# A change to a kernel

A Trainium2 kernel in Tile. Each change is traced through the code before it is run; then its result is given, and at the end why.

## The inputs

From the reference program:

~~~python
kernel_name = 'mk_conv_attn_hybrid_d2_conv_nchw128_f0ea8f'
~~~

The reference program's inputs, by name, type and shape:

~~~text
x: float32 [4, 128, 64, 64]
L0_conv_w_off: float32 [18, 128, 3, 3]
L0_conv_b_off: float32 [18]
L0_conv_w_mask: float32 [9, 128, 3, 3]
L0_conv_b_mask: float32 [9]
L0_conv_weight: float32 [128, 128, 3, 3]
L0_conv_bias: float32 [128]
L1_attn_rx_theta: float32 [8]
L1_attn_ry_theta: float32 [8]
L1_attn_w_comb: float32 [128, 128]
L1_attn_b_comb: float32 [128]
L1_attn_w1: float32 [512, 8]
L1_attn_b1: float32 [512]
L1_attn_w2: float32 [128, 512]
L1_attn_b2: float32 [128]
L1_attn_g1: float32 [128]
L1_attn_beta1: float32 [128]
L1_attn_g2: float32 [128]
L1_attn_beta2: float32 [128]
L1_ffn_router_w: float32 [128, 8]
L1_ffn_router_b: float32 [8]
L1_ffn_expert_w: float32 [8, 128, 128]
L1_ffn_expert_b: float32 [8, 128]
~~~

## The kernel

This version passes the check below. Parts that the changes do not touch are left out, as marked.

~~~python
import math
from contextlib import ExitStack
import concourse.bass as bass
import concourse.tile as tile
from concourse import mybir
from concourse.masks import make_identity
from concourse._compat import with_exitstack
F32 = mybir.dt.float32
I32 = mybir.dt.int32
F32R = mybir.dt.float32r
AF = mybir.ActivationFunctionType
ALU = mybir.AluOpType
AX = mybir.AxisListType
PE = mybir.EngineType.PE
DVE = mybir.EngineType.DVE
PSUM = bass.MemoryType.PSUM
DRAM = bass.MemoryType.DRAM
P = 128
C = 128
HH = 64
WW = 64
NPOS = HH * WW
NBLK = NPOS // P
CH = 512
NCH = NPOS // CH
KK = 9
HEADS = 16
HD = 8
NGRP = 4
FFN = 512
NE = 8
TW = WW + 3
LO = -2.0
HI = HH + 0.5
ROUND = 12582912.0
LAG = 2
NKT = 8
NP2 = 8
NF2 = 9
QW = 12
QG = 4 * QW
QR = HEADS * QW + 24
PI2_A = 6.28125
PI2_B = 2.0 * math.pi - PI2_A
SIN = (-0.1666666596354223, 0.00833324210801853, -0.00019822735835019672, 2.6347445557912756e-06)
class Beside:
    STEP = 1.82
    RATE = 0.37
    LATE = 0.30
    def __init__(self):
        self.now = self.credit = self.dve = self.pool = self.bank = 0.0
        self.lock = None
        self.rate = self.RATE
        self.queue = []
    def add(self, name, gen, rank):
        job = dict(name=name, gen=gen, rank=rank, ready=self.now, need=None)
        if self._next(job):
            self.queue.append(job)
            self.queue.sort(key=lambda j: j["rank"])
    def _next(self, job):
        job["need"] = next(job["gen"], None)
        return job["need"] is not None
    def _run(self, job):
        pe, dve, lat, hold, _ = job["need"]
        end = self.now
        if pe:
            end = self.now + 0.45 + pe
            self.credit -= pe
        if dve:
# ... lines 70 to 79 left out
    def _fits(self, job, backlog):
        pe, dve, lat, hold, after = job["need"]
        if max(job["ready"], after) > self.now + 0.3 or self.dve - self.now > backlog:
            return False
        return not pe or hold is None or not (
            self.lock not in (None, job) or (self.lock is None and self.bank > self.now + 0.4)
        )
    def step(self, backlog):
        self.now += self.STEP
        self.credit = min(self.credit + self.rate, self.RATE)
        for fills, limit in ((False, min(0.8, backlog)), (True, backlog), (False, backlog)):
            for _ in range(1 if fills else 8):
                job = next(
                    (j for j in self.queue
                     if (j["need"][0] > 0) == fills and self._fits(j, limit)), None
                )
                if job is None or (fills and self.credit - job["need"][0] < -self.LATE):
                    break
                self._run(job)
    def rank(self, name, rank):
        for j in self.queue:
            if j["name"] == name:
                j["rank"] = rank
        self.queue.sort(key=lambda j: j["rank"])
    def has(self, name):
        return any(j["name"] == name for j in self.queue)
    def force(self, name):
        job = next(j for j in self.queue if j["name"] == name)
        if self.lock not in (None, job):
            job = self.lock
        pe, dve, lat, hold, after = job["need"]
        self.now = max(self.now, job["ready"], after, self.dve - 2.0, self.bank if pe else 0.0)
        self.credit = 0.0
        self._run(job)
    def gathered(self):
        self.pool = max(self.pool, self.now + 1.0) + 5.2
        return self.pool + 6.0
    def powered(self):
        self.pool = max(self.pool, self.dve + 0.2) + 1.1
        self.floor = self.pool + 0.3
    def drain(self, name=None):
        while True:
            left = [j for j in self.queue if name is None or j["name"] == name]
            if not left:
                return
            job = left[0] if left[0]["need"][3] is None else self.lock or left[0]
            self._run(job)
FREE = -1.0
def need(pe=0.0, dve=0.0, lat=0.0, hold=False, after=0.0):
    return pe, dve, lat, hold, after
def ve(n, ops=1):
    return ops * (0.17 + n / 960.0)
MM256 = 0.44
MM128 = 0.23
def tr(n):
    return 0.13 + 0.115 * n
# ... lines 136 to 158 left out
):
    nc = tc.nc
    NB = x.shape[0]
    xf = x.rearrange("b c h w -> b c (h w)")
    of = out.rearrange("b c h w -> b c (h w)")
    cpool = ctx.enter_context(tc.tile_pool(name="const", bufs=1))
    big = ctx.enter_context(tc.tile_pool(name="big", bufs=1))
    work = ctx.enter_context(tc.tile_pool(name="work", bufs=2))
    dram = ctx.enter_context(tc.tile_pool(name="table", bufs=1, space=DRAM))
    ps_s = ctx.enter_context(tc.tile_pool(name="ps_s", bufs=3, space=PSUM))
    ps_a = ctx.enter_context(tc.tile_pool(name="ps_a", bufs=1, space=PSUM))
    ps_m = ctx.enter_context(tc.tile_pool(name="ps_m", bufs=1, space=PSUM))
    beside = Beside()
    prepared = {}
    progress = {}
    alone = []
    def misc(name):
        if alone:
            return ps_s.tile([P, 2, 512], F32, tag="sc", name=name)[:, 0, :]
        return ps_m.tile([P, 512], F32, tag="misc", name=name)
    def by_columns(dst, lhsT, rhs, start, stop):
        for c in range(0, P, 32):
            nc.tensor.matmul(
                dst[c : c + 32], lhsT=lhsT[:, c : c + 32], rhs=rhs, start=start, stop=stop
            )
    ident = cpool.tile([P, P], F32, name="ident")
    make_identity(nc, ident)
    expo = cpool.tile([P, 4], F32, name="expo")
    nc.vector.memset(expo, -0.5)
    def load(ap, shape, name):
        t = cpool.tile(shape, F32, name=name)
        nc.scalar.dma_start(out=t, in_=ap)
        return t
    def load_bc(ap, n, name):
        t = cpool.tile([P, n], F32, name=name)
        nc.scalar.dma_start(out=t, in_=ap.to_broadcast([P, n]))
        return t
    gm = load(gmean, [P, P], "gm")
    wom_sb = cpool.tile([P, KK, 32], F32, name="wom_sb")
    nc.vector.memset(wom_sb, 0.0)
    nc.scalar.dma_start(out=wom_sb[:, :, :27], in_=wom)
    bom_sb = cpool.tile([P, 1], F32, name="bom_sb")
# ... lines 201 to 211 left out
    vec_sb = cpool.tile([P, 6, C], F32, name="vec_sb")
# ... lines 213 to 215 left out
    rw_sb = cpool.tile([P, 32], F32, name="rw_sb")
    nc.vector.memset(rw_sb, 0.0)
    nc.scalar.dma_start(out=rw_sb[:, :NE], in_=rw)
    rb_sb = load_bc(rb, NE, "rb_sb")
    ew_sb = load(ew, [P, NE, C], "ew_sb")
    eb_sb = load(eb, [NE, C], "eb_sb")
    w1_4 = work.tile([32, FFN], F32, tag="f2", name="w1_4", bufs=NF2)
    for i in range(4):
        nc.scalar.dma_start(out=w1_4[HD * i : HD * (i + 1), :], in_=w1)
    is_lo = cpool.tile([32, 1], F32, name="is_lo")
    is_hi = cpool.tile([32, 1], F32, name="is_hi")
# ... lines 227 to 229 left out
    w1_h = work.tile([32, FFN], F32R, tag="f2", name="w1_h", bufs=NF2)
    w1_x = cpool.tile([32, FFN], F32R, name="w1_x")
# ... lines 232 to 235 left out
    down = cpool.tile([P, NE], F32, name="down")
    for e in range(NE):
        nc.vector.memset(down[:, e : e + 1], float(NE - e))
    def cosine(dst, a, n, r, cost):
        nc.vector.tensor_scalar(n, a, 1.0 / (2.0 * math.pi), ROUND, ALU.mult, ALU.add)
        nc.vector.tensor_scalar(n, n, ROUND, None, ALU.subtract)
        yield need(dve=2 * cost)
        for part in (PI2_A, PI2_B):
            nc.vector.scalar_tensor_tensor(a, n, -part, a, ALU.mult, ALU.add)
        yield need(dve=3 * cost)
        nc.vector.tensor_scalar(n, a, -1.0, -math.pi / 2.0, ALU.mult, ALU.add)
        nc.vector.scalar_tensor_tensor(a, a, -math.pi / 2.0, n, ALU.add, ALU.max)
        yield need(dve=2 * cost)
        nc.vector.tensor_tensor(n, a, a, ALU.mult)
        nc.vector.tensor_scalar(r, n, -SIN[-1], None, ALU.mult)
        yield need(dve=(len(SIN) - 1) * cost)
        for c in SIN[-2::-1]:
            nc.vector.scalar_tensor_tensor(r, r, -c, n, ALU.add, ALU.mult)
        yield need(dve=cost)
        nc.vector.scalar_tensor_tensor(dst, r, -1.0, a, ALU.add, ALU.mult)
    def rsqrt(dst, var, eps, n, tag):
        t = work.tile([P, n], F32, tag=tag, name=tag)
        nc.vector.tensor_scalar(t, var, eps, None, ALU.add)
        nc.gpsimd.tensor_tensor(dst, t, expo[:, :n], ALU.pow)
        beside.powered()
    cry = cpool.tile([P, HD], F32, name="cry")
    cry_n = cpool.tile([P, HD], F32, name="cry_n")
    cry_r = cpool.tile([P, HD], F32, name="cry_r")
    for _ in cosine(cry, ry_sb, cry_n, cry_r, 0.0):
        pass
    NFX = 2
    fxs = []
    for i in range(NFX):
        t = big.tile([P, 4, QR], F32, name=f"fx{i}")
        nc.gpsimd.memset(t, 0.0)
        h = t[:, :, : HEADS * QW].rearrange("p j (h d) -> p j h d", d=QW)
        nc.gpsimd.memset(h[:, :, :, HD : HD + 1], 1.0)
        fxs.append((t, h))
    NTAB = 2
    tabs = []
    zero = work.tile([TW, 2, 4 * C], F32, tag="t4", name="zero")
    nc.vector.memset(zero, 0.0)
    for i in range(NTAB):
        t = dram.tile([TW * TW, 4 * C], F32, name=f"tab{i}")
        tv = t.rearrange("(y x) c -> y x c", x=TW)
        for s in (0, TW - 2):
            nc.sync.dma_start(out=tv[s : s + 2].rearrange("y x c -> x y c"), in_=zero)
            nc.sync.dma_start(out=tv[2 : TW - 2, s : s + 2, :], in_=zero[: TW - 4])
        tabs.append(t)
    def parked(shape, name, n=2):
        return [
            [dram.tile(shape, F32, name=f"{name}{i}_{c}") for c in range(NCH)] for i in range(n)
        ]
    x2d = parked([P, 4, C], "x2d", NB)
    fqd = parked([P, 4, QR], "fqd")
    kTd = parked([P * NGRP, CH], "kTd")
    qTd = parked([P * NGRP, CH], "qTd")
    xtd = parked([P, 4, C], "xtd", NB)
    atd = parked([NGRP, P, CH], "atd", NB)
    etd = [[dram.tile([P, 4, 4 * P], F32, name=f"etd{g}_{i}") for i in range(4)] for g in range(NGRP)]
    def group_norm(b, xc, got):
        st = work.tile([P, 8, 6], F32, tag="gn_st", name=f"gn_st{b}")
        for i in range(8):
            yield need(dve=ve(512))
            nc.vector.bn_stats(st[:, i, :], xc[:, 512 * i : 512 * (i + 1)])
        yield need(dve=0.3, lat=0.3)
        mv = work.tile([P, 2], F32, tag="gn_mv", name=f"gn_mv{b}")
        nc.vector.bn_aggr(mv, st)
        yield need(pe=0.31, dve=0.4, lat=0.3)
        pm = misc(f"gn_pm{b}")
        nc.tensor.matmul(pm[:, 0:1], lhsT=gm, rhs=mv[:, 0:1], start=True, stop=True)
        mg = work.tile([P, 1], F32, tag="gn_mg", name=f"gn_mg{b}")
        nc.vector.tensor_copy(mg, pm[:, 0:1])
        d = work.tile([P, 1], F32, tag="gn_d", name=f"gn_d{b}")
        nc.vector.tensor_tensor(d, mv[:, 0:1], mg, ALU.subtract)
        nc.vector.scalar_tensor_tensor(d, d, d, mv[:, 1:2], ALU.mult, ALU.add)
        yield need(pe=0.31, dve=0.2, lat=0.2)
        pv = misc(f"gn_pv{b}")
        nc.tensor.matmul(pv[:, 0:1], lhsT=gm, rhs=d, start=True, stop=True)
        rs = work.tile([P, 1], F32, tag="gn_rs", name=f"gn_rs{b}")
        rsqrt(rs, pv[:, 0:1], 1e-5, 1, "gn_t")
        got.extend((mg, rs))
    def corner_table(b, xc, mg, rs, tab):
        tv = tab.rearrange("(y x) (k c) -> y x k c", x=TW, c=C)
        for ch in range(NBLK // 8):
            yield need(dve=ve(1024), lat=0.3)
            part = xc[:, 1024 * ch : 1024 * (ch + 1)]
            nc.vector.tensor_scalar(part, part, mg, rs, ALU.subtract, ALU.mult)
            tok = work.tile([P, 8, C], F32, tag="t4", name=f"tok{b}_{ch}")
            for i in range(0, 8, 4):
                yield need(pe=tr(4), dve=ve(512), lat=FREE)
                pt = misc(f"tok_ps{b}_{ch}_{i}")
                for n in range(4):
                    j = 8 * ch + i + n
                    nc.tensor.transpose(
                        pt[:, C * n : C * (n + 1)], xc[:, P * j : P * (j + 1)], ident
                    )
                nc.vector.tensor_copy(
                    tok[:, i : i + 4, :], pt.rearrange("p (i c) -> p i c", c=C)
                )
            for par in range(2):
                for k in range(4):
                    y0 = 16 * ch + par + 2 - k // 2
                    x0 = 2 - k % 2
                    nc.sync.dma_start(
                        out=tv[y0 : y0 + 15 : 2, x0 : x0 + WW, k, :].rearrange("y x c -> x y c"),
                        in_=tok[WW * par : WW * (par + 1)],
                    )
    def offsets(b, xn, idx, wt):
        xn3 = xn.rearrange("p (h w) -> p h w", w=WW)
        HB = NBLK // 2
        for half in range(2):
            blk = slice(HB * half, HB * (half + 1))
            def temp(name, n):
                return work.tile([P, HB, n], F32, tag="p2", name=f"{name}{b}_{half}", bufs=NP2)
            for n, k in enumerate((4, 0, 1, 2, 3, 5, 6, 7, 8)):
                for top in range(0, 8, 4):
                    last = n == KK - 1 and top == 4
                    yield need(pe=MM256, dve=ve(512) if last else 0.0, lat=0.2 if last else FREE, hold=not last)
# ... lines 355 to 368 left out
            oc = work.tile([P, 512], F32, tag="p2", name=f"oc{b}_{half}", bufs=NP2)
# ... lines 370 to 384 left out
            p = om[:, :, 0:18]
            nc.vector.tensor_tensor(p, p, grid_sb[:, blk, :], ALU.add)
            nc.vector.tensor_scalar(p, p, LO, HI, ALU.max, ALU.min)
            yield need(dve=ve(288, 3))
            fl, up, ix = temp("fl", 18), temp("up", 18), temp("ix", KK)
            nc.vector.tensor_scalar(fl, p, ROUND, None, ALU.add)
            nc.vector.tensor_scalar(fl, fl, ROUND, None, ALU.subtract)
            nc.vector.tensor_tensor(up, fl, p, ALU.is_gt)
            yield need(dve=ve(288, 2))
            nc.vector.tensor_tensor(fl, fl, up, ALU.subtract)
            nc.vector.tensor_tensor(p, p, fl, ALU.subtract)
            yield need(dve=ve(144, 3) + 0.6)
            def of_axis(t, a):
                return t.rearrange("p j (k a) -> p j k a", a=2)[:, :, :, a]
            nc.vector.tensor_scalar(mk, mk, 1.0, None, ALU.add)
            nc.vector.reciprocal(mk, mk)
            nc.vector.tensor_scalar(
                ix, of_axis(fl, 0), float(TW), 2.0 * TW + 2.0, ALU.mult, ALU.add
            )
            nc.vector.tensor_tensor(idx[:, blk, :], ix, of_axis(fl, 1), ALU.add)
            yield need(dve=ve(288))
            nc.vector.tensor_scalar(up, p, -1.0, 1.0, ALU.mult, ALU.add)
            for dy in range(2):
                yield need(dve=ve(144, 3), lat=0.2)
                nc.vector.tensor_tensor(ix, of_axis(p if dy else up, 0), mk, ALU.mult)
                for dx in range(2):
                    nc.vector.tensor_tensor(
                        wt[:, blk, :, 2 * dy + dx], ix, of_axis(p if dx else up, 1), ALU.mult
                    )
    def deform(b, tab, idx, wt):
        AHEAD = 3
        units = [(j, kg) for j in range(NBLK) for kg in range(3)]
        def gather(j, kg):
            v = work.tile([P, 3, 4 * C], F32, tag="v", name=f"v{b}_{j}_{kg}", bufs=AHEAD + 1)
            for k in range(3):
                kk = 3 * kg + k
                nc.gpsimd.indirect_dma_start(
                    out=v[:, k, :], out_offset=None, in_=tab,
                    in_offset=bass.IndirectOffsetOnAxis(ap=idx[:, j, kk : kk + 1], axis=0),
                )
            return v, beside.gathered()
        def weigh(v, landed, j, kg):
            v4 = v.rearrange("p k (q c) -> p (k q) c", c=C)
            w12 = wt[:, j, 3 * kg : 3 * kg + 3, :].rearrange("p k q -> p (k q)")
            yield need(dve=ve(1536), after=landed)
            nc.vector.tensor_tensor(v4, v4, w12[:, :, None].to_broadcast([P, 12, C]), ALU.mult)
            yield need(dve=ve(768) + ve(384))
            nc.vector.tensor_tensor(v[:, :, : 2 * C], v[:, :, : 2 * C], v[:, :, 2 * C :], ALU.add)
            nc.vector.tensor_tensor(v[:, :, :C], v[:, :, :C], v[:, :, C : 2 * C], ALU.add)
        ahead = [gather(*units[n]) for n in range(AHEAD)]
        yield from weigh(*ahead[0], *units[0])
        for n, (j, kg) in enumerate(units):
            progress[b] = 0.1 + 0.9 * n / len(units)
            if n + AHEAD < len(units):
                ahead.append(gather(*units[n + AHEAD]))
            if n + 1 < len(units):
                yield from weigh(*ahead[1], *units[n + 1])
            v, _ = ahead.pop(0)
            ch, i = divmod(j, 4)
            if i == 0 and kg == 0:
                sT = big.tile([P, KK, CH], F32, tag="xs", name=f"sT{b}_{ch}")
                xr = work.tile([P, CH], F32, tag="p2", name=f"xr{b}_{ch}", bufs=NP2)
                nc.sync.dma_start(out=xr, in_=xf[b, :, CH * ch : CH * (ch + 1)])
            yield need(pe=tr(3), dve=ve(384), lat=FREE)
            pt = misc(f"sT_ps{b}_{j}_{kg}")
            for k in range(3):
                nc.tensor.transpose(pt[:, P * k : P * (k + 1)], v[:, k, :C], ident)
            nc.vector.tensor_copy(
                sT[:, 3 * kg : 3 * kg + 3, P * i : P * (i + 1)],
                pt[:, : 3 * P].rearrange("p (k c) -> p k c", c=P),
            )
            if i < 3 or kg < 2:
                continue
            for k in range(KK):
                for hf in range(2):
                    last = k == KK - 1 and hf == 1
                    yield need(pe=MM256, dve=ve(512) if last else 0.0, lat=0.2 if last else FREE, hold=not last)
                    if k == 0 and hf == 0:
                        po = misc(f"conv_ps{b}_{ch}")
                    by_columns(
                        po[:, 256 * hf : 256 * (hf + 1)], wconv_sb[:, k, :],
                        sT[:, k, 256 * hf : 256 * (hf + 1)], k == 0 and hf == 0, last,
                    )
            nc.vector.scalar_tensor_tensor(xr, po, bconv_sb, xr, ALU.add, ALU.add)
# ... lines 469 to 472 left out
            x2 = work.tile([P, 4, C], F32, tag="p2", name=f"x2_{b}_{ch}", bufs=NP2)
            nc.vector.tensor_copy(x2, pt.rearrange("p (i c) -> p i c", c=C))
            nc.sync.dma_start(out=x2d[b][ch], in_=x2)
            mean = work.tile([P, 4], F32, tag="lt_m", name=f"mean{b}_{ch}")
            rstd = work.tile([P, 4], F32, tag="lt_r", name=f"rstd{b}_{ch}")
            yield from layer_norm_stats(x2, mean, rstd, "lt")
            yield from features(b, ch, x2, mean, rstd)
            prepared[b, ch] = beside.dve + 7.0
    def layer_norm_stats(src, mean, rstd, tag):
        mv = work.tile([P, 4, 2], F32, tag=f"{tag}_mv", name=f"{tag}_mv")
        for i in range(4):
            if i % 2 == 0:
                yield need(dve=2 * (ve(128) + 0.15))
            st = work.tile([P, 6], F32, tag=f"{tag}_st", name=f"{tag}_st", bufs=4)
            nc.vector.bn_stats(st, src[:, i, :])
            nc.vector.bn_aggr(mv[:, i, :], st)
        yield need(dve=0.2, lat=0.2)
        nc.vector.tensor_copy(mean, mv[:, :, 0])
        rsqrt(rstd, mv[:, :, 1], 1e-5, 4, f"{tag}_t")
    def normalized(dst, src, mean, rstd):
        for i in range(4):
            nc.vector.tensor_scalar(
                dst[:, i, :], src[:, i, :], mean[:, i : i + 1], rstd[:, i : i + 1],
                ALU.subtract, ALU.mult,
            )
    def features(b, ch, x2, mean, rstd):
        def temp(name, shape=(P, 4 * C), dt=F32):
            return work.tile(list(shape), dt, tag="p2", name=f"{name}{b}_{ch}", bufs=NP2)
        fx, f4 = fxs[ch % NFX]
        xt, a, n, r = temp("xt"), temp("ra"), temp("rn"), temp("rr")
        yield need(dve=ve(128, 4))
        normalized(xt.rearrange("p (i c) -> p i c", c=C), x2, mean, rstd)
        nc.sync.dma_start(out=xtd[b][ch].rearrange("p i c -> p (i c)"), in_=xt)
        yield need(dve=ve(512, 2))
        a8 = a.rearrange("p (h d) -> p h d", d=HD)
        x8 = xt.rearrange("p (h d) -> p h d", d=HD)
        nc.vector.tensor_tensor(a8, x8, rx_sb[:, None, :].to_broadcast([P, 64, HD]), ALU.add)
        yield from cosine(a, a, n, r, ve(512))
        c8 = a.rearrange("p (j h d) -> p j h d", j=4, d=HD)
        q8 = n.rearrange("p (j h d) -> p j h d", j=4, d=HD)
        yield need(dve=ve(64, 7))
# ... lines 514 to 516 left out
        yield need(dve=ve(64, 7), lat=0.2)
# ... lines 518 to 522 left out
        yield need(pe=tr(4), dve=ve(512, 2))
# ... lines 524 to 535 left out
    def prepare(b):
        xs = big.tile([P, KK, CH], F32, tag="xs", name=f"xc{b}")
# ... lines 538 to 543 left out
        yield need(lat=8.0)
        got = []
        yield from group_norm(b, xc, got)
        yield from corner_table(b, xc, *got, tab)
        idx = work.tile([P, NBLK, KK], I32, tag="idx", name=f"idx{b}", bufs=1)
        wt = work.tile([P, NBLK, KK, 4], F32, tag="wt", name=f"wt{b}", bufs=1)
        yield from offsets(b, xc, idx, wt)
        yield from deform(b, tab, idx, wt)
    def bc4(v):
        return v[:, None, :].to_broadcast([P, 4, C])
    def temp2(name, shape=(P, 4, C)):
        return work.tile(list(shape), F32, tag="f2", name=name, bufs=NF2)
    def transposed(src, tag, got):
        yield need(pe=tr(4), dve=ve(512), lat=0.2)
        pt = misc(f"{tag}_ps")
        for i in range(4):
            nc.tensor.transpose(pt[:, P * i : P * (i + 1)], src[:, i, :], ident)
        t = temp2(f"{tag}T", (P, 512))
        nc.vector.tensor_copy(t, pt)
        got.append(t)
    def attention_out(b, ch, r, aT, a4):
        sums = a4.rearrange("p i c -> p (i c)")
        yield need(dve=ve(512))
# ... lines 567 to 571 left out
        yield need(dve=ve(512), lat=0.2)
        nc.vector.tensor_tensor(aT, aT, sums, ALU.mult)
        for i in range(4):
# ... lines 575 to 578 left out
            by_columns(
                po[:, C * i : C * (i + 1)], aT[:, P * i : P * (i + 1)], wcomb_sb, True, True
            )
        nc.vector.tensor_tensor(r, r, po.rearrange("p (i c) -> p i c", c=C), ALU.add)
        m = work.tile([P, 4], F32, tag="ln_m", name=f"m1{b}_{ch}")
        rs = work.tile([P, 4], F32, tag="ln_r", name=f"r1{b}_{ch}")
        yield from layer_norm_stats(r, m, rs, "ln")
        yield need(dve=ve(128, 4))
        normalized(a4, r, m, rs)
        yield need(dve=ve(512, 2), lat=0.2)
        nc.vector.tensor_tensor(a4, a4, bc4(g1), ALU.mult)
        nc.vector.tensor_tensor(a4, a4, bc4(beta1), ALU.add)
    def feed_forward(b, ch, x4, a4):
        z3 = [
            work.tile([P, 4, HD], F32, tag=f"zf{k}", name=f"zf{k}{b}_{ch}") for k in range(3)
        ]
        zf = z3[0]
        yield need(dve=3 * ve(32))
        nc.vector.tensor_copy(zf, a4[:, :, :HD])
        yield from cosine(zf, *z3, ve(32))
        zx = work.tile([P, 4, 4, HD], F32, tag="zx", name=f"zx{b}_{ch}")
        yield need(dve=ve(32, 4), lat=0.2)
        nc.vector.tensor_tensor(zf, zf, cry[:, None, :].to_broadcast([P, 4, HD]), ALU.mult)
        nc.vector.tensor_copy(zx[:, :, 0, :].bitcast(F32R), zf)
        nc.vector.tensor_tensor(zx[:, :, 2, :].bitcast(F32R), zf, zx[:, :, 0, :], ALU.subtract)
        nc.vector.tensor_copy(zx[:, :, 1::2, :], zx[:, :, 0::2, :])
        yield need(pe=tr(4), dve=ve(512), lat=0.2)
        pz = misc(f"z_ps{b}_{ch}")
        for i in range(4):
            nc.tensor.transpose(
                pz[:32, P * i : P * (i + 1)], zx[:, i].rearrange("p l d -> p (l d)"), ident
            )
        zT = work.tile([32, 512], F32R, tag="zT", name=f"zT{b}_{ch}", bufs=1)
        nc.vector.tensor_copy(zT, pz[:32, :])
        hT = []
        for f in range(FFN // P):
            yield need(pe=0.43, dve=ve(512), lat=FREE if f < 3 else 0.2)
            ph = misc(f"h_ps{b}_{ch}_{f}")
            nc.tensor.matmul(ph, lhsT=w1_x[:, P * f : P * (f + 1)], rhs=zT, start=True, stop=True)
            h = temp2(f"h{b}_{ch}_{f}", (P, 512))
            nc.vector.tensor_scalar(h, ph, b1_sb[:, f : f + 1], 0.0, ALU.add, ALU.max)
            hT.append(h)
        yield need(dve=ve(512))
        nc.vector.tensor_tensor(a4, a4, bc4(b2), ALU.add)
        for i in range(4):
            for f in range(FFN // P):
                if f % 2 == 0:
                    last = i == 3 and f == 2
                    yield need(pe=2 * MM128, dve=ve(512) if last else 0.0, lat=0.0 if last else FREE, hold=not last)
                if i == 0 and f == 0:
                    pf = misc(f"f_ps{b}_{ch}")
                by_columns(
                    pf[:, C * i : C * (i + 1)], hT[f][:, P * i : P * (i + 1)], w2_sb[:, f, :],
                    f == 0, f == FFN // P - 1,
                )
        nc.vector.tensor_tensor(a4, a4, pf.rearrange("p (i c) -> p i c", c=C), ALU.add)
        m = work.tile([P, 4], F32, tag="ln_m", name=f"m2{b}_{ch}")
        rs = work.tile([P, 4], F32, tag="ln_r", name=f"r2{b}_{ch}")
        yield from layer_norm_stats(a4, m, rs, "ln")
        yield need(dve=ve(128, 4))
        normalized(a4, a4, m, rs)
        yield need(dve=ve(512, 2))
        nc.vector.tensor_tensor(a4, a4, bc4(g2), ALU.mult)
        nc.vector.tensor_tensor(a4, a4, bc4(beta2), ALU.add)
        yield need(dve=ve(512))
        nc.vector.tensor_tensor(x4, x4, a4, ALU.add)
    def experts(b, ch, x4):
        m = work.tile([P, 4], F32, tag="ln_m", name=f"m3{b}_{ch}")
        rs = work.tile([P, 4], F32, tag="ln_r", name=f"r3{b}_{ch}")
        yield from layer_norm_stats(x4, m, rs, "ln")
        yield need(dve=ve(128, 4), lat=0.2)
        u = temp2(f"u{b}_{ch}")
        normalized(u, x4, m, rs)
        got = []
        yield from transposed(u, f"u{b}_{ch}", got)
        uT = got.pop()
        def small(name, n=NE):
            return work.tile([P, 4, n] if n > 1 else [P, 4], F32, tag=name, name=f"{name}{b}_{ch}")
        def bcx(t):
            return t[:, :, None].to_broadcast([P, 4, NE])
        lg, ex, eq, gt = small("lg"), small("ex"), small("eq"), small("gt")
        mx, sm = small("mx", 1), small("sm", 1)
        down4 = down[:, None, :].to_broadcast([P, 4, NE])
        yield need(pe=MM128, dve=ve(128), lat=0.2)
        pl = misc(f"l_ps{b}_{ch}")
        for i in range(4):
            nc.tensor.matmul(
                pl[32 * i : 32 * (i + 1), :P], lhsT=rw_sb, rhs=uT[:, P * i : P * (i + 1)],
                start=True, stop=True,
            )
        lT = work.tile([P, P], F32, tag="lT", name=f"lT{b}_{ch}", bufs=1)
        nc.vector.tensor_copy(lT, pl[:, :P])
        yield need(pe=tr(1), dve=ve(32, 3), lat=2.0)
        pt = misc(f"lt_ps{b}_{ch}")
        nc.tensor.transpose(pt[:, :P], lT, ident)
        nc.vector.tensor_tensor(
            lg, pt[:, :P].rearrange("p (i e) -> p i e", e=32)[:, :, :NE],
            rb_sb[:, None, :].to_broadcast([P, 4, NE]), ALU.add,
        )
        nc.vector.tensor_reduce(mx, lg, AX.X, ALU.max)
        nc.vector.tensor_tensor(lg, lg, bcx(mx), ALU.subtract)
        nc.scalar.activation(ex, lg, AF.Exp)
        for rnd in range(2):
            yield need(dve=ve(32, 7), lat=0.2)
            nc.vector.tensor_reduce(mx, ex, AX.X, ALU.max)
            nc.vector.tensor_tensor(eq, ex, bcx(mx), ALU.is_equal)
            nc.vector.tensor_tensor(eq, eq, down4, ALU.mult)
            nc.vector.tensor_reduce(sm, eq, AX.X, ALU.max)
            nc.vector.tensor_tensor(eq, bcx(sm), down4, ALU.is_equal)
            if rnd == 0:
                nc.vector.tensor_tensor(gt, ex, eq, ALU.mult)
                nc.vector.scalar_tensor_tensor(ex, eq, -2.0, ex, ALU.mult, ALU.add)
            else:
                nc.vector.tensor_tensor(lg, ex, eq, ALU.mult)
                nc.vector.tensor_tensor(gt, gt, lg, ALU.add)
        yield need(dve=ve(32, 3), lat=0.2)
        nc.vector.tensor_reduce(sm, gt, AX.X, ALU.add)
        nc.vector.reciprocal(sm, sm)
        nc.vector.tensor_tensor(gt, gt, bcx(sm), ALU.mult)
        yield need(pe=tr(4), dve=ve(512), lat=0.2)
        pg = misc(f"g_ps{b}_{ch}")
        for i in range(4):
            nc.tensor.transpose(pg[:NE, P * i : P * (i + 1)], gt[:, i, :], ident)
        gT = temp2(f"gT{b}_{ch}", (NE, 512))
        nc.vector.tensor_copy(gT, pg[:NE, :])
        for i in range(4):
            if i % 2 == 0:
                yield need(pe=2 * MM128, dve=ve(512) if i else 0.0, lat=FREE, hold=not i)
            if i == 0:
                pb = misc(f"eb_ps{b}_{ch}")
            nc.tensor.matmul(
                pb[:, C * i : C * (i + 1)], lhsT=gT[:, P * i : P * (i + 1)], rhs=eb_sb,
                start=True, stop=True,
            )
        nc.vector.tensor_tensor(x4, x4, pb.rearrange("p (i c) -> p i c", c=C), ALU.add)
        for i in range(4):
            w = work.tile([P, NE, C], F32, tag="t4", name=f"eo{b}_{ch}_{i}")
            for hf in range(2):
                for part in range(2):
                    yield need(pe=MM256, dve=ve(512) if part else 0.0, lat=FREE, hold=not part)
                    if part == 0:
                        pe = misc(f"e_ps{b}_{ch}_{i}_{hf}")
                    e0 = 4 * hf + 2 * part
                    by_columns(
                        pe[:, 256 * part : 256 * (part + 1)], uT[:, P * i : P * (i + 1)],
                        ew_sb[:, e0 : e0 + 2, :].rearrange("p e c -> p (e c)"), True, True,
                    )
                nc.vector.tensor_tensor(
                    w[:, 4 * hf : 4 * (hf + 1), :], pe.rearrange("p (e c) -> p e c", c=C),
                    gt[:, i, 4 * hf : 4 * (hf + 1), None].to_broadcast([P, 4, C]), ALU.mult,
                )
            yield need(dve=ve(512))
            nc.vector.tensor_tensor(w[:, :4, :], w[:, :4, :], w[:, 4:, :], ALU.add)
            yield need(dve=ve(256) + ve(128, 2), lat=0.2)
            nc.vector.tensor_tensor(w[:, :2, :], w[:, :2, :], w[:, 2:4, :], ALU.add)
            nc.vector.tensor_tensor(w[:, 0, :], w[:, 0, :], w[:, 1, :], ALU.add)
            nc.vector.tensor_tensor(x4[:, i, :], x4[:, i, :], w[:, 0, :], ALU.add)
        got = []
        yield from transposed(x4, f"y{b}_{ch}", got)
        nc.sync.dma_start(out=of[b, :, CH * ch : CH * (ch + 1)], in_=got.pop())
    def finish(b, ch):
        x4 = temp2(f"x4_{b}_{ch}")
        nc.sync.dma_start(out=x4, in_=x2d[b][ch])
        rows = atd[b][ch].rearrange("g (h d) n -> (g h) d n", d=32)
        aT = temp2(f"aT{b}_{ch}", (P, CH))
        nc.sync.dma_start(out=aT, in_=rows[:, :HD])
        a4 = temp2(f"a4_{b}_{ch}")
        nc.sync.dma_start(
            out=a4.rearrange("p i c -> p (i c)"),
            in_=rows[:, HD : HD + 1].to_broadcast([HEADS, HD, CH]),
        )
        r = temp2(f"r{b}_{ch}")
        nc.sync.dma_start(out=r, in_=xtd[b][ch])
        yield need(lat=4.0)
        yield from attention_out(b, ch, r, aT, a4)
        yield from feed_forward(b, ch, x4, a4)
        yield from experts(b, ch, x4)
    def park_context(b, g, sc, cu):
        nc.sync.dma_start(out=atd[b][sc][g], in_=cu)
        groups[b, sc] = groups.get((b, sc), 0) + 1
        if groups[b, sc] == NGRP:
            done.append((b, sc))
            if len(done) == 1:
                beside.add("finish", finishing(), 1)
    def turn(es, run, t):
        b, g, sc = runs[run][:3]
        c, kt = divmod(t, 4)
        st = work.tile([P, 4, 4, P], F32, tag="st", name=f"st{run}_{t}", bufs=1)
        beside.dve = max(beside.dve, beside.now + 0.9)
        for pr in range(2):
            nc.vector.transpose(
                out=st[:, :, 2 * pr : 2 * pr + 2, :].rearrange("p o h (q j) -> p o (h q) j", j=32),
                in_=es[pr].rearrange("p h (q o i) -> p o (h q) i", o=4, i=32),
            )
            beside.dve += ve(1024)
        turned = etd[g][kt].rearrange("(o i) r x -> r i o x", i=32)
        for r in range(4):
            nc.sync.dma_start(
                out=turned[r], in_=st[32 * r : 32 * (r + 1)].rearrange("p o h x -> p o (h x)")
            )
    def fetch(run, kt):
        e = work.tile([P, 4, 4, P], F32, tag="et", name=f"et{run}_{kt}", bufs=2)
        nc.sync.dma_start(
            out=e.rearrange("p r h x -> p (r h x)"),
            in_=etd[runs[run][1]][kt].rearrange("p r x -> p (r x)"),
        )
        fetched[run, kt] = e, beside.now + 9.0
    def from_turned(run, acc):
        b, g, sc = runs[run][:3]
        qf = keys[b, g, takes[run]][1]
        for kt in range(4):
            e, landed = fetched.pop((run, kt))
            for half in range(2):
                yield need(pe=MM256, hold=None, after=landed)
                for t in (2 * half, 2 * half + 1):
                    for h in range(4):
                        nc.tensor.matmul(
                            acc[32 * h : 32 * (h + 1), P * kt : P * (kt + 1)],
                            lhsT=qf[:, t, QW * h : QW * h + 32],
                            rhs=e[:, :, h, 32 * t : 32 * (t + 1)],
                            start=False, stop=False,
                        )
            if kt + 2 < 4:
                fetch(run, kt + 2)
    keys, queries = {}, {}
    fetched = {}
    groups, done = {}, []
    def finishing():
        while done:
            yield from finish(*done[0])
            done.pop(0)
    def load_keys(b, g, c):
        k = work.tile([P, CH], F32R, tag="kT", name=f"kT{b}_{g}_{c}", bufs=NKT)
        nc.sync.dma_start(out=k.bitcast(F32), in_=kTd[b % 2][c][P * g : P * (g + 1)])
        q = work.tile([P, 4, QG + 24], F32, tag="qf", name=f"qf{b}_{g}_{c}", bufs=NKT)
        nc.sync.dma_start(out=q, in_=fqd[b % 2][c][:, :, QG * g : QG * (g + 1) + 24])
        keys[b, g, c] = (k, q)
    def load_queries(run):
        b, g, sc = runs[run][:3]
        if run not in queries and (b, sc) in prepared:
            q = work.tile([P, CH], F32R, tag="qT", name=f"qT{run}", bufs=2)
            nc.sync.dma_start(out=q.bitcast(F32), in_=qTd[b % 2][sc][P * g : P * (g + 1)])
            queries[run] = q
    def scores(run, t):
        b, g = runs[run][:2]
        ps = [
            ps_s.tile([P, 2, 512], F32, tag="sc", name=f"sc{run}_{t}_{pr}") for pr in range(2)
        ]
        kT, qT = keys[b, g, t // 4][0], queries[run]
        for i in range(4):
            h = 32 * i
            nc.tensor.matmul(
                ps[i // 2][:, i % 2, :],
                lhsT=kT[h : h + 32, P * (t % 4) : P * (t % 4 + 1)],
                rhs=qT[h : h + 32, :],
                start=True, stop=True,
            )
        es = []
        for pr in range(2):
            e = work.tile([P, 2, 512], F32, tag="e", name=f"e{run}_{t}_{pr}", bufs=6)
            nc.scalar.activation(e, ps[pr], AF.Exp, scale=1.0 / math.sqrt(HD))
            es.append(e)
        return es
    def context(acc, run, t, es):
        b, g, _, ts, _ = runs[run]
        qf = keys[b, g, t // 4][1]
        for h in range(4):
            nc.tensor.matmul(
                acc[32 * h : 32 * (h + 1), :],
                lhsT=qf[:, t % 4, QW * h : QW * h + 32],
                rhs=es[h // 2][:, h % 2, :],
                start=(t == ts[0]), stop=(t == ts[-1]),
            )
    WHOLE, FIRST, MORE, LAST = range(4)
# ... lines 853 to 855 left out
    for c in range(NCH):
        last = c == NCH - 1
        for sc in range(c):
            runs.append((0, 0, sc, range(4 * c, 4 * c + 4), LAST if last else MORE))
        runs.append((0, 0, c, range(4 * c + 4), WHOLE if last else FIRST))
    for b in range(NB):
        if b < NB - 1:
# ... lines 863 to 867 left out
        for g, sc in order:
# ... lines 869 to 871 left out
            if sc % 2 == 0:
                shared = ts[4 * sc + 4 : 4 * sc + 8]
                ts = [t for t in ts if t not in shared]
                for i, t in enumerate(shared):
                    ts.insert(3 + 7 * i, t)
                    gives.add((len(runs), t))
            else:
                del ts[4 * sc - 4 : 4 * sc]
                takes[len(runs)] = sc - 1
            runs.append((b, g, sc, ts, WHOLE))
    steps = [(run, t) for run, r in enumerate(runs) for t in r[3]]
    ends = [0]
    for r in runs:
        ends.append(ends[-1] + len(r[3]))
    of_batch = {runs[i][0]: ends[i + 1] for i in range(len(runs))}
    parts = {}
    alone.append(True)
    beside.add("prepare", prepare(0), 2)
    while (0, 0) not in prepared:
        beside.force("prepare")
    alone.clear()
    def at_hand(step):
        run, t = steps[step]
        b, g, sc = runs[run][:3]
        if (b, g) == (0, 0):
            for c in (sc, t // 4):
                if prepared.get((b, c), beside.now + 1.0) > beside.now:
                    return False
                if (b, g, c) not in keys:
                    load_keys(b, g, c)
        load_queries(run)
        return True
    def left(run, c):
        ts = runs[run][3]
        used = [i for i, t in enumerate(ts) if t // 4 == c]
        return used[-1] if used else len(ts) - 6
    es = []
    moved = [0] * len(runs)
    n = issued = begun = 0
    beside.rate = 1.0
    with tc.manual_schedule(engines={PE, DVE}):
        while n < len(steps):
            if issued < len(steps) and issued <= n + LAG and at_hand(issued):
                es.append(scores(*steps[issued]))
                issued += 1
            elif issued <= n:
                if beside.has("prepare"):
                    beside.force("prepare")
                else:
                    beside.now += beside.STEP
                continue
            run, t = steps[n]
            b, g, sc, ts, kind = runs[run]
            following = runs[run + 1] if run + 1 < len(runs) else None
            at = n - ends[run]
            streaming = (b, g) == (0, 0)
# ... lines 928 to 933 left out
            else:
                backlog = 0.4 if at >= len(ts) - 3 else 3.2
            if b + 1 < NB:
                share = (n - begun) / (of_batch[b] - 80 - begun)
                beside.rank("prepare", 2 if progress.get(b + 1, 0.0) > share else 0.5)
            beside.step(backlog)
            if issued <= n + LAG and issued < len(steps) and at_hand(issued):
                continue
            if t == ts[0]:
                acc = ps_a.tile([P, 512], F32, tag="acc", name=f"acc{run}")
                if not beside.has("prepare") and b + 1 < NB and (b + 1, 0) not in prepared:
                    beside.rate = beside.RATE
                    begun = n
                    beside.add("prepare", prepare(b + 1), 2)
            if following:
                if following[0] != b and at == 0:
                    beside.drain("prepare")
                if at == min(4, len(ts) - 1):
                    load_queries(run + 1)
                while following[:2] != (b, g) and moved[run] < NCH and left(run, moved[run]) <= at:
                    load_keys(*following[:2], moved[run])
                    moved[run] += 1
                if run + 1 in takes and at == len(ts) - 5:
                    fetch(run + 1, 0)
                    fetch(run + 1, 1)
            if at == len(ts) - 1:
                beside.drain("turned")
            context(acc, run, t, es.pop(0))
            n += 1
            if at == 0 and run in takes:
                beside.add("turned", from_turned(run, acc), -1)
            if at < len(ts) - 1:
                continue
            beside.dve = max(beside.dve, beside.now + 1.9) + ve(512)
            if kind == FIRST:
                parts[sc] = temp2(f"part{sc}", (P, 512))
                nc.vector.tensor_copy(parts[sc], acc)
            elif kind == MORE:
                nc.vector.tensor_tensor(parts[sc], parts[sc], acc, ALU.add)
            else:
                cu = work.tile([P, 512], F32, tag="cu", name=f"cu{run}")
                if kind == LAST:
                    nc.vector.tensor_tensor(cu, parts.pop(sc), acc, ALU.add)
                else:
                    nc.vector.tensor_copy(cu, acc)
                park_context(b, g, sc, cu)
    alone.append(True)
    beside.drain()
def host_layout(i):
    import numpy as np
    def a(name):
        return np.asarray(i[name])
    def taps(w):
        return w.transpose(1, 2, 3, 0).reshape(C, KK, -1)
    def row(name):
        return a(name).reshape(1, -1)
    pos = np.arange(NPOS)
    tap = np.arange(KK)
    gy = (pos // WW - 1)[:, None] + (tap // 3)[None, :]
    gx = (pos % WW - 1)[:, None] + (tap % 3)[None, :]
    grid = np.stack([gy, gx], -1).reshape(NBLK, P, 18).transpose(1, 0, 2).astype(np.float32)
    ch = np.arange(C)
    gmean = (0.25 * (ch[:, None] // 4 == ch[None, :] // 4)).astype(np.float32)
    v = {
        "x": a("x"),
        "wom": np.concatenate([taps(a("L0_conv_w_off")), taps(a("L0_conv_w_mask"))], axis=2),
        "bom": np.concatenate([row("L0_conv_b_off"), row("L0_conv_b_mask")], axis=1).T,
        "wconv": taps(a("L0_conv_weight")),
        "bconv": row("L0_conv_bias"),
        "rx": row("L1_attn_rx_theta"),
        "ry": row("L1_attn_ry_theta"),
# ... lines 1005 to 1023 left out
def kernel(**inputs):
    import concourse.bacc as _bacc
    import concourse.tile as _tile
    from concourse import mybir as _mybir
    from concourse.bass_utils import run_bass_kernel_spmd as _run
    nc = _bacc.Bacc("TRN2", target_bir_lowering=False, num_devices=1)
    arrays, args = {}, []
    for name, t in host_layout(inputs).items():
        arrays[f"in_{name}_dram"] = t
        args.append(
            nc.dram_tensor(
# ... lines 1035 to 1038 left out
    args.append(nc.dram_tensor("out_0_dram", shape, F32, kind="ExternalOutput").ap())
# ... lines 1040 to 1044 left out
~~~

## The check

Each version is built for the chip and then run in the instruction-level simulator with its race detector on. The run must end, and the outputs must be finite and agree with the reference within bounds. A version can fail by a data race, a semaphore race, a deadlock, NaN or inf, wrong values, a read of memory that it has not written, or a refusal by the build. The simulator fills memory that was never written with NaN and refuses most reads of bytes that still belong to an earlier tile. Tile gives a tile its slot at its first write; tiles of one tag take their slots in the order in which the code first writes them, while other ready work may be reordered; a deadlock over slots is found when the kernel is built.

## Change 1, to the kernel above

~~~diff
--- before.py
+++ after.py
@@ -36,7 +36,8 @@
 LAG = 2
 NKT = 8
 NP2 = 8
-NF2 = 9
+NV = 4
+NF2 = 13
 QW = 12
 QG = 4 * QW
 QR = HEADS * QW + 24
@@ -273,7 +274,7 @@
         fxs.append((t, h))
     NTAB = 2
     tabs = []
-    zero = work.tile([TW, 2, 4 * C], F32, tag="t4", name="zero")
+    zero = work.tile([P, 3, 4 * C], F32, tag="v", name="zero", bufs=NV)[:TW, :2]
     nc.vector.memset(zero, 0.0)
     for i in range(NTAB):
         t = dram.tile([TW * TW, 4 * C], F32, name=f"tab{i}")
@@ -321,7 +322,8 @@
             yield need(dve=ve(1024), lat=0.3)
             part = xc[:, 1024 * ch : 1024 * (ch + 1)]
             nc.vector.tensor_scalar(part, part, mg, rs, ALU.subtract, ALU.mult)
-            tok = work.tile([P, 8, C], F32, tag="t4", name=f"tok{b}_{ch}")
+            tok = work.tile([P, 3, 4 * C], F32, tag="v", name=f"tok{b}_{ch}", bufs=NV)
+            tok = tok.rearrange("p k (q c) -> p (k q) c", c=C)[:, :8]
             for i in range(0, 8, 4):
                 yield need(pe=tr(4), dve=ve(512), lat=FREE)
                 pt = misc(f"tok_ps{b}_{ch}_{i}")
@@ -412,10 +414,10 @@
                         wt[:, blk, :, 2 * dy + dx], ix, of_axis(p if dx else up, 1), ALU.mult
                     )
     def deform(b, tab, idx, wt):
-        AHEAD = 3
+        AHEAD = NV - 1
         units = [(j, kg) for j in range(NBLK) for kg in range(3)]
         def gather(j, kg):
-            v = work.tile([P, 3, 4 * C], F32, tag="v", name=f"v{b}_{j}_{kg}", bufs=AHEAD + 1)
+            v = work.tile([P, 3, 4 * C], F32, tag="v", name=f"v{b}_{j}_{kg}", bufs=NV)
             for k in range(3):
                 kk = 3 * kg + k
                 nc.gpsimd.indirect_dma_start(
@@ -712,7 +714,7 @@
             )
         nc.vector.tensor_tensor(x4, x4, pb.rearrange("p (i c) -> p i c", c=C), ALU.add)
         for i in range(4):
-            w = work.tile([P, NE, C], F32, tag="t4", name=f"eo{b}_{ch}_{i}")
+            ws = [temp2(f"eo{b}_{ch}_{i}_{hf}") for hf in range(2)]
             for hf in range(2):
                 for part in range(2):
                     yield need(pe=MM256, dve=ve(512) if part else 0.0, lat=FREE, hold=not part)
@@ -724,11 +726,12 @@
                         ew_sb[:, e0 : e0 + 2, :].rearrange("p e c -> p (e c)"), True, True,
                     )
                 nc.vector.tensor_tensor(
-                    w[:, 4 * hf : 4 * (hf + 1), :], pe.rearrange("p (e c) -> p e c", c=C),
+                    ws[hf], pe.rearrange("p (e c) -> p e c", c=C),
                     gt[:, i, 4 * hf : 4 * (hf + 1), None].to_broadcast([P, 4, C]), ALU.mult,
                 )
             yield need(dve=ve(512))
-            nc.vector.tensor_tensor(w[:, :4, :], w[:, :4, :], w[:, 4:, :], ALU.add)
+            w = ws[0]
+            nc.vector.tensor_tensor(w, w, ws[1], ALU.add)
             yield need(dve=ve(256) + ve(128, 2), lat=0.2)
             nc.vector.tensor_tensor(w[:, :2, :], w[:, :2, :], w[:, 2:4, :], ALU.add)
             nc.vector.tensor_tensor(w[:, 0, :], w[:, 0, :], w[:, 1, :], ALU.add)
@@ -758,8 +761,8 @@
         groups[b, sc] = groups.get((b, sc), 0) + 1
         if groups[b, sc] == NGRP:
             done.append((b, sc))
-            if len(done) == 1:
-                beside.add("finish", finishing(), 1)
+            if len(active) < 2:
+                beside.add("finish", finishing(), 1 + len(active))
     def turn(es, run, t):
         b, g, sc = runs[run][:3]
         c, kt = divmod(t, 4)
@@ -802,11 +805,12 @@
                 fetch(run, kt + 2)
     keys, queries = {}, {}
     fetched = {}
-    groups, done = {}, []
+    groups, done, active = {}, [], []
     def finishing():
+        active.append(True)
         while done:
-            yield from finish(*done[0])
-            done.pop(0)
+            yield from finish(*done.pop(0))
+        active.pop()
     def load_keys(b, g, c):
         k = work.tile([P, CH], F32R, tag="kT", name=f"kT{b}_{g}_{c}", bufs=NKT)
         nc.sync.dma_start(out=k.bitcast(F32), in_=kTd[b % 2][c][P * g : P * (g + 1)])
@@ -971,7 +975,7 @@
             elif kind == MORE:
                 nc.vector.tensor_tensor(parts[sc], parts[sc], acc, ALU.add)
             else:
-                cu = work.tile([P, 512], F32, tag="cu", name=f"cu{run}")
+                cu = work.tile([P, 512], F32, tag="cu", name=f"cu{run}", bufs=1)
                 if kind == LAST:
                     nc.vector.tensor_tensor(cu, parts.pop(sc), acc, ALU.add)
                 else:
~~~

### Trace

1. Hunks in order.
- H1: `NV = 4` is new; `NF2` goes 9 to 13 (tag "f2").
- H2: `zero` moves from tag "t4" to tag "v", shape [128,3,512], view `[:TW, :2]`.
- H3: `tok` moves to "v", viewed as [128,12,128], first 8.
- H4: `AHEAD = NV - 1`, `bufs=NV`; the values stay 3 and 4.
- H5 to H6: `w` ("t4") becomes two "f2" tiles `ws[0]`, `ws[1]` of [128,4,128].
- H7 to H8: up to two `finishing()` jobs, ranks 1 and 2; `done.pop(0)` comes before `finish`.
- H9: `cu` gets `bufs=1`.

2. SBUF, per partition. "t4" was 2 × 4096 B = 8 KiB, and its three printed users are gone. "cu" drops from 2 × 2 KiB to 2 KiB. "f2" gains 4 × 2 KiB. "v" stays 4 × 6144 B. The net is −8 −2 +8 = −2 KiB, so space does not grow, unless a left-out line uses "t4".

3. `zero`: `memset` covers [67,2,512], and the DMAs read `zero` and `zero[:63]`, the same region. `tok`: two copies write `[:, 0:4]` and `[:, 4:8]`, and the DMAs read `tok[64*par : 64*(par+1)]`, 8 × 128 contiguous elements. Every byte read is written. The eight `tok` tiles are freed by their DMAs before `deform`, where three gathers ahead plus the current one need 4 slots, which equals NV. Closed.

4. `ws`: `ws[hf]` is written whole from `pe` times the gate. `w = ws[0] + ws[1]` equals the old `w[:, :4] + w[:, 4:]`, and `w[:, :2]`, `w[:, 2:4]` lie inside 4. The values are unchanged. `cu` is freed by the DMA in `park_context`, which waits on nothing later, so one slot only serialises.

5. `active`: `Beside.add` calls `_next`, so `active.append(True)` and `done.pop(0)` run at once. The rank argument is evaluated first, giving 1 or 2. A third chunk stays in `done` until a job loops. No chunk is lost or run twice. A second job starts only when `done` receives a chunk while one is active; the `order` lines (863 to 871) are left out.

6. Does the final `beside.drain()` interleave two jobs? `job = left[0] if left[0]["need"][3] is None else self.lock or left[0]` runs the lock holder to its release, then `left[0]` to its end, and the other job afterwards. Interleaving therefore comes from `step`, and from a second job standing half done while the first one runs.

7. PSUM "misc" has one slot (`ps_m`, bufs=1) in the main loop. Tiles that live across a yield (`pf`, `pb`, `pe`, `po`) use `hold=not last`, `hold=not i` or `hold=not part`, and `_fits` refuses another PE job while `self.lock not in (None, job)`. `pz`, `ph`, `pl`, `pt`, `pg` are written and read inside one segment. The lock lines of `_run` are left out; the printed test compares jobs, not names, so it separates two finish jobs as it separates any two jobs.

8. "f2" peak per job. `finish` takes x4, aT, a4, r (4). aT and r die in `attention_out`. `feed_forward` holds x4, a4 and four `hT` (6). `experts` holds x4, u then uT, gT, later x4, uT, ws0, ws1 (4), and a new `ws` pair is first written after the old pair's last read in code. Two jobs peak at 6 + 6 = 12 ≤ 13. `parts` holds up to 7 tiles only in the runs (0,0), before any chunk reaches four groups. Counting live tiles, 13 suffices. If slots instead rotate strictly, x4 lives across 3 + 4 + 3 + 8 = 18 allocations of its own job. The passing code has 10 such allocations against 9 slots, so allocation is from a free pool. Closed.

9. Two-slot tags live across yields: "ln_m", "ln_r", "ln_mv", "zf0..2", "zx", "lg", "ex", "eq", "gt", "mx", "sm". Each job holds at most one per tag: m1 dies at `normalized(a4, r, m, rs)` before m2 is written, and `gt` dies in the last expert step before the next chunk. Two jobs need 2, the pool default. "ln_st" and "ln_t" are written and read within a segment. `prepare` uses "lt_*". Closed.

10. One-slot tags: `zT` and `lT`, both `bufs=1`. Can job B write one while job A still has reads to come in code order?
- `zT` is written by `nc.vector.tensor_copy(zT, pz[:32, :])`, then read by four matmuls, each after `yield need(pe=0.43, ..., lat=FREE if f < 3 else 0.2)` with `hold=False`. It lives across four yields with no lock.
- `lT` is written by `tensor_copy(lT, pl[:, :P])` and read by `nc.tensor.transpose(pt[:, :P], lT, ident)` after one unlocked yield.

11. Following the overlap for `zT`, with DVE and PE in code order under `tc.manual_schedule(engines={PE, DVE})`. A writes zT_A and yields. B runs its segment: transposes into pz_B (the only "misc" slot), then the copy to zT_B, which needs the slot held by zT_A. That slot frees after A's matmul f=3. A's matmul f=0 needs ph_A0 in "misc", held by pz_B until B's copy finishes. That is a cycle over slots, independent of engine order. After `alone.append(True)` there are 3 "sc" slots. The cycle is sure in the main loop. `lT` gives the same cycle: pl_B holds "misc", and pt_A needs it.

12. Does the overlap occur? Both jobs run the same sequence, so it requires them to be within about four segments of each other. Per `step`, one PE segment runs, chosen by rank among jobs that fit. The rank-1 job wins when ready; the other fills its latency gaps. When the rank-1 job ends its chunk and pops another, it starts behind the rank-2 job and, having priority, overtakes it. In overtaking it passes every point, including where the slower job stands. A collision needs one job parked after its `zT` or `lT` write when the other one reaches the same write. While the faster job is in its DVE-only segments, the slower job gets the PE fill slot and tends to move through its `ph` segments and out of the window. The `lT` window carries `lat=2.0`, a little over one STEP of 1.82, during which the other job runs freely; if it is just behind, it writes its own `lT`. This depends on timing constants and on left-out lines, so it cannot be settled by hand. The trace is deterministic, so it happens at build or never.

13. Forecast. No race, unwritten read or value change was found: Tile orders the conflicting accesses to the changed tiles, and steps 3 and 4 cover the new views. The one fault is the slot cycle of step 11 on `zT` or `lT`, left at `bufs=1` while "f2" was raised for two jobs. With 8 chunks per batch and repeated overtaking between identical jobs, at least one meeting in these windows is more likely than not, and the build would report it as a deadlock. A pass needs the jobs never to meet there.

Verdict before the run: it deadlocks (chance of passing: 40 in 100).

### Result

The version deadlocked.

~~~text
DeadlockException: Deadlock detected!
Tile v3_1_1_47200 (needed by I-47203, InstDMACopy from kernel.py::423) is waiting for a slot of tag 'v' of pool 'work' (bufs=4); all of that tag's slots are held by v3_0_0_46824, v3_0_1_46834, v3_0_2_46844, v3_1_0_47008.
Tile qT97_47040 (needed by I-47041, InstDMACopy from kernel.py::824) is waiting for a slot of tag 'qT' of pool 'work' (bufs=2); all of that tag's slots are held by qT95_45732, qT96_46405.
Tile qf2_2_6_46805 (needed by I-46806, InstDMACopy from kernel.py::818) is waiting for a slot of tag 'qf' of pool 'work' (bufs=8); all of that tag's slots are held by qf2_1_6_45561, qf2_1_7_45633, qf2_2_0_46763, qf2_2_1_46767, qf2_2_2_46771, qf2_2_3_46775, qf2_2_4_46779, qf2_2_5_46783.
Tile zT1_0_46719 (needed by I-46720, InstTensorCopy from kernel.py::614) is waiting for a slot of tag 'zT' of pool 'work' (bufs=1); all of that tag's slots are held by zT0_7_45930.
Tile h_ps0_7_1_46739 (needed by I-46740, InstMatmult from kernel.py::619) is waiting for a slot of tag 'misc' of pool 'ps_m' (bufs=1); all of that tag's slots are held by z_ps1_0_46714.
Tile kT2_2_7_46909 (needed by I-46910, InstDMACopy from kernel.py::816) is waiting for a slot of tag 'kT' of pool 'work' (bufs=8); all of that tag's slots are held by kT2_1_7_45631, kT2_2_0_46761, kT2_2_1_46765, kT2_2_2_46769, kT2_2_3_46773, kT2_2_4_46777, kT2_2_5_46781, kT2_2_6_46803.
If the tiles on a line above must be live at the same time, raise bufs= for their tag or give some of them another tag.
  line 1044, in kernel: with _tile.TileContext(nc) as tc:
~~~

## Trying a fix

Step 11 found this cycle: zT1_0_46719 waits on zT0_7_45930, while h_ps0_7_1_46739 waits on z_ps1_0_46714. Each finish job needs its own zT and lT slot; tag "f2", already sized for two jobs, supplies both without more space.

~~~diff
--- before.py
+++ after.py
@@ -611,5 +611,5 @@
                 pz[:32, P * i : P * (i + 1)], zx[:, i].rearrange("p l d -> p (l d)"), ident
             )
-        zT = work.tile([32, 512], F32R, tag="zT", name=f"zT{b}_{ch}", bufs=1)
+        zT = work.tile([32, 512], F32R, tag="f2", name=f"zT{b}_{ch}", bufs=NF2)
         nc.vector.tensor_copy(zT, pz[:32, :])
         hT = []
@@ -669,5 +669,5 @@
                 start=True, stop=True,
             )
-        lT = work.tile([P, P], F32, tag="lT", name=f"lT{b}_{ch}", bufs=1)
+        lT = work.tile([P, P], F32, tag="f2", name=f"lT{b}_{ch}", bufs=NF2)
         nc.vector.tensor_copy(lT, pl[:, :P])
         yield need(pe=tr(1), dve=ve(32, 3), lat=2.0)
~~~

The z and l copies no longer wait for the other job. The peak stays 6 per job: zT joins x4, a4 and three hT, and the fourth hT is written only after the last read of zT. lT joins only x4 and uT. So 12 of 13 slots are used, and SBUF shrinks by 2.5 KiB. The risk is a left-out user of "f2" or a later deadlock that this one hid; the other waits look downstream. Chance of passing: 85 in 100.

The patched version passed the check.

The run confirms that no slot deadlock is left with `zT` and `lT` in "f2"; the patched version was not run on a chip. The patch cures the fault for the check, keeps both finish jobs and gives up only the dedicated slots, by the printed lines with one of 13 "f2" slots spare at the peak. The `lT` hunk was not tested alone, so its need is not proven.

## Why change 1 failed

The rule, from the code and the message: a tile may wait for a slot only if the last uses of the slot's holder can run without the waiting write. In straight code such as this kernel's, as many slots as tiles that are live at once in code order are enough. Here the holder's matmuls needed the "misc" slot, which only the waiting copy could free. Before the change, `if len(done) == 1`, with `done.pop(0)` only after `finish`, allowed one finishing job, so a second `zT` or `lT` was never written before the first one's last read, and one slot each was enough.

On a chip. The build stops while the instructions are being ordered, so no program exists and nothing reaches a chip.

The trace in hindsight. Steps 10 and 11 decided it: `zT` at `bufs=1` across unlocked yields, with the single "misc" slot. For this cycle the message differs only in the blocked matmul, `f = 1` rather than `f = 0`. Step 12's doubt is settled: the jobs met, at chunks (0,7) and (1,0). The `lT` fault is not shown by any run; the patched version removes it too.

Step 3 is false in "The eight `tok` tiles": the loop is `range(NBLK // 8)` with `NBLK` = 32, so there are four per batch. The miscount does not touch the cycle. Step 12 is false in "The `lT` window carries `lat=2.0`": `_fits` does not use `lat`, so it can only delay what follows the segment that its `need` precedes, and here that segment already reads `lT`. The `need` before the segment that writes `lT` has `lat=0.2`. This does not touch the `zT` cycle either. Steps 2, 5, 7 and 12 rested on left-out lines.

To carry over. When a change lets two copies of one generator interleave, list every tile that lives across a yield and check that its tag has a slot per copy, or that the holder's last reads can run without the write that waits. A `bufs=1` tile filled from a one-slot PSUM tag and read by matmuls into that same tag forms a slot cycle once a second copy fills the PSUM slot while the first tile still has reads to come.
